# Attention-probability and quantized-activation transposes moved from the tensor engine to sync-queue DMA, with a deeper software pipeline

A Trainium2 kernel in raw Bass for eight cores, reviewed for correctness before it was run.

## The reference

~~~python
import numpy as np
import jax
import jax.numpy as jnp
def _softmax(x, axis=-1):
    return jax.nn.softmax(x, axis=axis)
def _gelu(x):
    return jax.nn.gelu(x, approximate=True)
def _silu(x):
    return jax.nn.silu(x)
def _sigmoid(x):
    return jax.nn.sigmoid(x)
def _layernorm(x, axis=-1, eps=1e-5):
    m = jnp.mean(x, axis=axis, keepdims=True)
    v = jnp.var(x, axis=axis, keepdims=True)
    return (x - m) / jnp.sqrt(v + eps)
def _scatter_add(tgt, idx, src, axis=0):
    return tgt.at[idx].add(src)
def _segment_sum(src, seg, n):
    return jax.ops.segment_sum(src, seg, n)
kernel_name = 'mk_seq_preln_d1_jaxref_1024_ff8b7b'
def setup_inputs(seed: int = 0):
    np.random.seed(seed)
    _w = jnp.asarray
    def _L0_attn_setup():
        import jax, jax.numpy as jnp
        import numpy as np
        D = 1024
        key = jax.random.key(seed)
        k0, k1, k2, k3 = jax.random.split(key, 4)
        x = jax.random.normal(k0, (4, 2048, D), dtype=jnp.float32)
        Wk = jax.random.normal(k1, (D, D), dtype=jnp.float32) * 0.02
        Wq = jax.random.normal(k2, (D, D), dtype=jnp.float32) * 0.02
        Wv = jax.random.normal(k3, (D, D), dtype=jnp.float32) * 0.02
        return {'x': x, 'Wk': Wk, 'Wq': Wq, 'Wv': Wv}
    _L0_attn_in = _L0_attn_setup()
    def _L0_ffn_setup():
        import jax, jax.numpy as jnp
        import numpy as np
        B, S, IN, OUT = (4, 8192, 1024, 1024)
        EPS = 1e-06
        def _xla_quantized_matmul(x2d, weight_q, weight_scale):
            amax = jnp.max(jnp.abs(x2d), axis=-1, keepdims=True)
            x_scale = jnp.maximum(amax, EPS) / 127.0
            x_q = jnp.clip(jnp.round(x2d / x_scale), -128, 127).astype(jnp.int8)
            acc = jax.lax.dot_general(x_q, weight_q, (((1,), (1,)), ((), ())), preferred_element_type=jnp.int32)
            return acc.astype(jnp.float32) * x_scale * weight_scale[None, :]
        key = jax.random.key(seed)
        k1, k2, k3, k4 = jax.random.split(key, 4)
        x = jax.random.normal(k1, (B, S, IN), dtype=jnp.float32)
        weight_q = jax.random.randint(k2, (OUT, IN), -128, 128, dtype=jnp.int32).astype(jnp.int8)
        weight_scale = jax.random.uniform(k3, (OUT,), dtype=jnp.float32, minval=0.001, maxval=0.01)
        bias = jax.random.normal(k4, (OUT,), dtype=jnp.float32) * 0.01
        return {'x': x, 'weight_q': weight_q, 'weight_scale': weight_scale, 'bias': bias}
    _L0_ffn_in = _L0_ffn_setup()
    _d = {
        "L0_attn_x": _L0_attn_in["x"],
        "L0_attn_Wk": _L0_attn_in["Wk"],
        "L0_attn_Wq": _L0_attn_in["Wq"],
        "L0_attn_Wv": _L0_attn_in["Wv"],
        "L0_ffn_weight_q": _L0_ffn_in["weight_q"],
        "L0_ffn_weight_scale": _L0_ffn_in["weight_scale"],
        "L0_ffn_bias": _L0_ffn_in["bias"],
    }
    _x0 = _d["L0_attn_x"]
    _d["L0_attn_x"] = jax.random.normal(jax.random.fold_in(jax.random.key(seed), 1), (8, 2048, 1024), dtype=_x0.dtype)
    del _x0
    return _d
def reference(L0_attn_x, L0_attn_Wk, L0_attn_Wq, L0_attn_Wv, L0_ffn_weight_q, L0_ffn_weight_scale, L0_ffn_bias):
    def _L0_attn_ref(x, Wk, Wq, Wv):
        import jax, jax.numpy as jnp
        import numpy as np
        D = 1024
        K = x @ Wk
        Q = x @ Wq
        V = x @ Wv
        N = Q.shape[-2]
        d = K.shape[-1]
        scores = jnp.einsum('bnd,bmd->bnm', Q, K) / jnp.sqrt(jnp.float32(d))
        causal = jnp.tril(jnp.ones((N, N), dtype=bool))
        scores = jnp.where(causal[None, :, :], scores, -jnp.inf)
        attn = jax.nn.softmax(scores, axis=-1)
        return attn @ V
    def _L0_ffn_ref(x, weight_q, weight_scale, bias):
        import jax, jax.numpy as jnp
        import numpy as np
        B, S, IN, OUT = (4, 8192, 1024, 1024)
        EPS = 1e-06
        def _xla_quantized_matmul(x2d, weight_q, weight_scale):
            amax = jnp.max(jnp.abs(x2d), axis=-1, keepdims=True)
            x_scale = jnp.maximum(amax, EPS) / 127.0
            x_q = jnp.clip(jnp.round(x2d / x_scale), -128, 127).astype(jnp.int8)
            acc = jax.lax.dot_general(x_q, weight_q, (((1,), (1,)), ((), ())), preferred_element_type=jnp.int32)
            return acc.astype(jnp.float32) * x_scale * weight_scale[None, :]
        orig_shape = x.shape
        x2d = x.reshape(-1, orig_shape[-1])
        out = _xla_quantized_matmul(x2d, weight_q, weight_scale)
        out = out.reshape(*orig_shape[:-1], out.shape[-1])
        out = out + bias
        return out
    x = L0_attn_x
    x = x + _L0_attn_ref(_layernorm(x, axis=-1), L0_attn_Wk, L0_attn_Wq, L0_attn_Wv)
    x = x + _L0_ffn_ref(_layernorm(x, axis=-1), L0_ffn_weight_q, L0_ffn_weight_scale, L0_ffn_bias)
    return x
~~~

## The kernel before

This version passed the check below.

~~~python
import numpy as np
import ml_dtypes
from contextlib import ExitStack
import concourse.bass as bass
import concourse.mybir as mybir
from concourse.bass_utils import run_bass_kernel_spmd
F32 = mybir.dt.float32
BF16 = mybir.dt.bfloat16
I8 = mybir.dt.int8
AF = mybir.ActivationFunctionType
ALU = mybir.AluOpType
AX = mybir.AxisListType
S, D = 2048, 1024
NT = S // 128
KC = D // 128
C_RND = 12582912.0
NEG_MASK = -1.0e30
LN_EPS = 1e-5
Q_EPS = 1e-6
NQB = 6
NV = 2 * NT
NM = 2 * KC
NQ = 4 * KC
N_GROUPS = NV + NM + NQ
NX = 6
ORDER = [t for z in range(NT // 2) for t in (NT - 1 - z, z)]
LAG = 3
SEMS = (
    "d_ident", "d_wqt", "d_mask", "d_wsb", "d_bb",
    "d_wv0", "d_wv1", "d_wv2", "d_wv3", "d_wq0", "d_wq1", "d_wq2", "d_wq3",
    "d_wk0", "d_wk1", "d_wk2", "d_wk3",
    "d_x0", "d_x1", "d_x2", "d_x3", "d_x4", "d_x5",
    "d_xr0", "d_xr1", "d_y0", "d_y1",
    "s_eps", "s_bn", "s_stat", "s_ln", "s_rstd", "s_xn",
    "s_trx", "s_xnT", "s_grp", "s_evV", "s_evW",
    "s_sc", "s_max", "s_bias", "s_exp", "s_lsum", "s_linv",
    "s_trA", "s_AT", "s_av", "s_x1", "s_x1b",
    "s_bn2", "s_stat2", "s_negm2", "s_ln2", "s_rstd2", "s_nmr2", "s_xn1",
    "s_amax", "s_xsc", "s_inv", "s_xqf", "s_rnd", "s_trq", "s_xqT",
    "s_ffn", "s_t2", "s_out",
)
def build_nc():
    nc = bass.Bass("TRN2", target_bir_lowering=False,
                   dynamic_dma_scratch_size=8192)
    x_h = nc.dram_tensor("x", [S, D], F32, kind="ExternalInput").ap()
    wqT_h = nc.dram_tensor("wqT", [D, D], F32, kind="ExternalInput").ap()
    wkT_h = nc.dram_tensor("wkT", [D, D], F32, kind="ExternalInput").ap()
    wv_h = nc.dram_tensor("wv", [D, D], F32, kind="ExternalInput").ap()
    wqt_h = nc.dram_tensor("wqt", [D, D], I8, kind="ExternalInput").ap()
    wsb_h = nc.dram_tensor("wsb", [128, D], F32, kind="ExternalInput").ap()
    bb_h = nc.dram_tensor("bb", [128, D], F32, kind="ExternalInput").ap()
    mask_h = nc.dram_tensor("mask", [128, 128], BF16, kind="ExternalInput").ap()
    ident_h = nc.dram_tensor("ident", [128, 128], BF16, kind="ExternalInput").ap()
    y_h = nc.dram_tensor("y", [S, D], F32, kind="ExternalOutput").ap()
    off = [(nc.sbuf_base + 31) & ~31]
    def at(name, shape, dtype):
        nbytes = int(np.prod(shape[1:])) * mybir.dt.size(dtype)
        nbytes = (nbytes + 31) & ~31
        h = nc.alloc_sbuf_tensor_at(name, shape, dtype, offset=off[0])
        off[0] += nbytes
        return h
    junk = at("junk_sb", [128, D], BF16)
    ident = at("ident_sb", [128, 128], BF16)
    mask = at("mask_sb", [128, 128], BF16)
    st1 = [at(f"st1_{i}", [128, 32], F32) for i in range(4)]
    eps = at("eps", [128, 8], F32)
    st3 = [at(f"st3_{i}", [128, 32], F32) for i in range(6)]
    wsb = at("wsb_sb", [128, D], F32)
    bb = at("bb_sb", [128, D], F32)
    xr = [at(f"xr{i}", [128, D], F32) for i in range(2)]
    xnT = at("xnT", [128, KC * S], BF16)
    Vt = at("Vt", [128, NT * D], BF16)
    R = off[0]
    wqTs = at("wqT_sb", [128, KC * D], BF16)
    wkTs = at("wkT_sb", [128, KC * D], BF16)
    off[0] = R
    QT = at("QT", [128, KC * S], BF16)
    R = off[0]
    wvs = at("wv_sb", [128, KC * D], BF16)
    off[0] = R
    wqt = at("wqt_sb", [128, KC * D], BF16)
    R = off[0]
    Wm = at("Wm", [128, KC * D], BF16)
    xbuf = [at(f"xbuf{i}", [128, D], F32) for i in range(NX)]
    xnbuf = [at(f"xnbuf{i}", [128, D], BF16) for i in range(3)]
    p12_top = off[0]
    off[0] = R
    A_sb = at("A_sb", [128, S], BF16)
    AT_sb = at("AT_sb", [128, S], BF16)
    x1 = [at(f"x1_{i}", [128, D], F32) for i in range(2)]
    x1b = [at(f"x1b{i}", [128, D], F32) for i in range(3)]
    xn1 = at("xn1", [128, D], F32)
    xqf = at("xqf", [128, D], F32)
    xq = [at(f"xq{i}", [128, D], BF16) for i in range(2)]
    xqT = at("xqT", [128, D], BF16)
    t2 = at("t2", [128, D], F32)
    outf = [at(f"outf{i}", [128, D], F32) for i in range(2)]
    top = max(off[0], p12_top)
    assert top <= nc.sbuf_top, f"SBUF overflow: {top} > {nc.sbuf_top}"
    nc.sbuf_base = top
    psBF = nc.alloc_psum_tensor("psBF", [128, 2048], BF16)
    psF1 = nc.alloc_psum_tensor("psF1", [128, 1024], F32)
    psF2 = nc.alloc_psum_tensor("psF2", [128, 1024], F32)
    psF3 = nc.alloc_psum_tensor("psF3", [128, 1024], F32)
    def psT(par):
        return psBF[:, par * 1024:(par + 1) * 1024]
    def psQ(b):
        t_ = (psF1, psF2, psF3)[b // 2]
        return t_[:, (b % 2) * 512:(b % 2 + 1) * 512]
    psS = (psF1, psF2)
    psAT = [psBF[:, 0:1024], psBF[:, 1024:2048]]
    psMM = psF3
    groups = [("v", t, sl) for t in range(NT) for sl in range(2)]
    groups += [("m", ac, sl) for ac in range(KC) for sl in range(2)]
    groups += [("q", c, b4) for b4 in range(4) for c in range(KC)]
    def grp_dst(kind, c, b4):
        if kind == "v":
            return Vt[:, c * D + b4 * 512: c * D + (b4 + 1) * 512]
        if kind == "m":
            return Wm[:, c * D + b4 * 512: c * D + (b4 + 1) * 512]
        return QT[:, c * S + b4 * 512: c * S + (b4 + 1) * 512]
    def grp_ops(kind, c, b4, kc):
        if kind == "v":
            return (xnT[:, kc * S + c * 128: kc * S + (c + 1) * 128],
                    wvs[:, kc * D + b4 * 512: kc * D + (b4 + 1) * 512])
        if kind == "m":
            return (wqTs[:, kc * D + c * 128: kc * D + (c + 1) * 128],
                    wkTs[:, kc * D + b4 * 512: kc * D + (b4 + 1) * 512])
        return (Wm[:, kc * D + c * 128: kc * D + (c + 1) * 128],
                xnT[:, kc * S + b4 * 512: kc * S + (b4 + 1) * 512])
    def halves(i):
        nch = ORDER[i] + 1
        return [(lo, min(lo + 8, nch)) for lo in range(0, nch, 8)]
    def nhalf(i):
        return sum(len(halves(n)) for n in range(i + 1))
    def half_left(i, k):
        for n in range(i - 1, -1, -1):
            if len(halves(n)) > k:
                return nhalf(n - 1) + k + 1
        return 0
    def wide(i):
        return sum(len(halves(n)) == 2 for n in range(i + 1))
    with ExitStack() as ctx:
        e = ctx.enter_context
        sem = {s: e(nc.semaphore(s)) for s in SEMS}
        def wait(eng, name, n):
            if n > 0:
                eng.wait_ge(sem[name], n)
        def wait_x(eng, t):
            eng.wait_ge(sem[f"d_x{t % NX}"], 16 * (t // NX + 1))
        def sync_program(sy):
            sy.dma_start(ident[:], ident_h).then_inc(sem["d_ident"], 16)
            for t in range(NT):
                if 3 <= t <= 6:
                    sy.wait_ge(sem[f"d_wv{t - 3}"], 16)
                if t >= NX:
                    sy.wait_ge(sem["s_xn"], t - NX + 1)
                sy.dma_start(xbuf[t % NX][:], x_h[t * 128:(t + 1) * 128, :]).then_inc(
                    sem[f"d_x{t % NX}"], 16)
            sy.dma_start(mask[:], mask_h).then_inc(sem["d_mask"], 16)
            sy.dma_start(wsb[:], wsb_h).then_inc(sem["d_wsb"], 16)
            sy.dma_start(bb[:], bb_h).then_inc(sem["d_bb"], 16)
            for it in range(NT + LAG):
                i, j = it, it - LAG
                if i < NT:
                    ti = ORDER[i]
                    if i >= 2:
                        sy.wait_ge(sem["s_x1"], 2 * (i - 1))
                    sy.dma_start(xr[i % 2][:], x_h[ti * 128:(ti + 1) * 128, :]).then_inc(
                        sem[f"d_xr{i % 2}"], 16)
                if j >= 0:
                    tj = ORDER[j]
                    sy.wait_ge(sem["s_out"], j + 1)
                    sy.dma_start(y_h[tj * 128:(tj + 1) * 128, :], outf[j % 2][:]).then_inc(
                        sem[f"d_y{j % 2}"], 16)
            sy.wait_ge(sem["d_y0"], 16 * (NT // 2))
            sy.wait_ge(sem["d_y1"], 16 * (NT // 2))
        def gpsimd_program(g):
            def load_pair(w_sb, w_dram, p, name):
                g.dma_start(
                    w_sb[:, 2 * p * D:(2 * p + 2) * D].rearrange("p (c d) -> p c d", d=D),
                    w_dram[p * 256:(p + 1) * 256, :].rearrange("(c p) d -> p c d", p=128)
                ).then_inc(sem[name], 16)
            for p in range(4):
                load_pair(wvs, wv_h, p, f"d_wv{p}")
            for p in range(4):
                load_pair(wqTs, wqT_h, p, f"d_wq{p}")
                load_pair(wkTs, wkT_h, p, f"d_wk{p}")
            g.wait_ge(sem["s_grp"], NV)
            g.dma_start(wqt[:].rearrange("p (c d) -> p c d", d=D),
                        wqt_h.rearrange("(c p) d -> p c d", p=128)).then_inc(sem["d_wqt"], 16)
            g.wait_ge(sem["s_grp"], N_GROUPS)
            g.wait_ge(sem["d_bb"], 16)
            for it in range(NT + LAG):
                h, j = it - 1, it - LAG
                if 0 <= h < NT:
                    g.wait_ge(sem["s_x1"], 2 * (h + 1))
                    if h >= 3:
                        g.wait_ge(sem["s_out"], h - 2)
                    g.tensor_add(x1b[h % 3][:], x1[h % 2][:], bb[:]).then_inc(sem["s_x1b"], 1)
                if j >= 0:
                    g.wait_ge(sem["s_t2"], 2 * (j + 1))
                    g.wait_ge(sem["s_x1b"], j + 1)
                    if j >= 2:
                        g.wait_ge(sem[f"d_y{j % 2}"], 16 * (j // 2))
                    g.tensor_add(outf[j % 2][:], t2[:], x1b[j % 3][:]).then_inc(sem["s_out"], 1)
        def tensor_program(te):
            def transposes(t):
                if t == 0:
                    te.wait_ge(sem["d_ident"], 16)
                te.wait_ge(sem["s_xn"], t + 1)
                wait(te, "s_xnT", t - 1)
                for c in range(KC):
                    ins = te.transpose(psT(t % 2)[:, c * 128:(c + 1) * 128],
                                       xnbuf[t % 3][:, c * 128:(c + 1) * 128], ident[:])
                ins.then_inc(sem["s_trx"], 1)
            def bank_free(g):
                if g >= NQB:
                    if g - NQB < NV:
                        te.wait_ge(sem["s_evV"], g - NQB + 1)
                    else:
                        te.wait_ge(sem["s_evW"], g - NQB - NV + 1)
            def group(g):
                bank_free(g)
                for kc in range(KC):
                    lhsT, rhs = grp_ops(*groups[g], kc)
                    ins = te.matmul(psQ(g % NQB), lhsT, rhs, start=(kc == 0),
                                    stop=(kc == KC - 1))
                ins.then_inc(sem["s_grp"], 1)
            def six_groups(g0, names):
                for kc in range(KC):
                    if g0 == 0 and kc == 6:
                        transposes(3)
                    if kc % 2 == 0:
                        for name in names:
                            te.wait_ge(sem[f"{name}{kc // 2}"], 16)
                    for g in range(g0, g0 + NQB):
                        if kc == 0:
                            bank_free(g)
                        lhsT, rhs = grp_ops(*groups[g], kc)
                        ins = te.matmul(psQ(g % NQB), lhsT, rhs, start=(kc == 0),
                                        stop=(kc == KC - 1))
                        if kc == KC - 1:
                            ins.then_inc(sem["s_grp"], 1)
            for t in range(3):
                transposes(t)
            te.wait_ge(sem["s_xnT"], 3)
            six_groups(0, ["d_wv"])
            for t in range(3, NT):
                if t + 1 < NT:
                    transposes(t + 1)
                te.wait_ge(sem["s_xnT"], t + 1)
                group(2 * t)
                group(2 * t + 1)
            six_groups(NV, ["d_wq", "d_wk"])
            for g in range(NV + NQB, NV + NM):
                group(g)
            te.wait_ge(sem["s_evW"], NM)
            for g in range(NV + NM, N_GROUPS):
                group(g)
            def scores(i):
                ti = ORDER[i]
                for k, (lo, hi) in enumerate(halves(i)):
                    wait(te, "s_exp", half_left(i, k))
                    nb = (hi - lo) * 128
                    for kc in range(KC):
                        for b in range(0, nb, 512):
                            n = min(512, nb - b)
                            masked = lo + (b + n) // 128 == ti + 1
                            c0 = kc * S + lo * 128 + b
                            ins = te.matmul(psS[k][:, b:b + n],
                                            QT[:, kc * S + ti * 128: kc * S + (ti + 1) * 128],
                                            xnT[:, c0:c0 + n], start=(kc == 0),
                                            stop=(kc == KC - 1 and not masked))
                    if hi == ti + 1:
                        ins = te.matmul(psS[k][:, nb - 128:nb], ident[:], mask[:],
                                        start=False, stop=True)
                    ins.then_inc(sem["s_sc"], 1)
            def transpose_q(j):
                te.wait_ge(sem["s_rnd"], j + 1)
                te.wait_ge(sem["s_AT"], nhalf(min(j + LAG - 2, NT - 2)) + 1)
                wait(te, "s_xqT", j)
                for c in range(KC):
                    ins = te.transpose(psAT[0][:, c * 128:(c + 1) * 128],
                                       xq[j % 2][:, c * 128:(c + 1) * 128], ident[:])
                ins.then_inc(sem["s_trq"], 1)
            def attend(h):
                nch = ORDER[h] + 1
                te.wait_ge(sem["s_AT"], nhalf(h - 1) + 1)
                for sl in range(2):
                    wait(te, "s_t2", 2 * (h - LAG + 1) + sl - 1)
                    for jj in range(nch):
                        if jj == 8 and sl == 0:
                            te.wait_ge(sem["s_AT"], nhalf(h))
                        ins = te.matmul(psMM[:, sl * 512:(sl + 1) * 512],
                                        AT_sb[:, jj * 128:(jj + 1) * 128],
                                        Vt[:, jj * D + sl * 512: jj * D + (sl + 1) * 512],
                                        start=(jj == 0), stop=(jj == nch - 1))
                    ins.then_inc(sem["s_av"], 1)
            def feed_forward(j):
                te.wait_ge(sem["s_xqT"], j + 1)
                for sl in range(2):
                    if j + LAG - 1 < NT:
                        te.wait_ge(sem["s_x1"], 2 * (j + LAG - 1) + sl + 1)
                    else:
                        te.wait_ge(sem["s_t2"], 2 * (j - 1) + sl + 1)
                    for kc in range(KC):
                        ins = te.matmul(psMM[:, sl * 512:(sl + 1) * 512],
                                        xqT[:, kc * 128:(kc + 1) * 128],
                                        wqt[:, kc * D + sl * 512: kc * D + (sl + 1) * 512],
                                        start=(kc == 0), stop=(kc == KC - 1))
                    ins.then_inc(sem["s_ffn"], 1)
            def transpose_a(i):
                for k, (lo, hi) in enumerate(halves(i)):
                    te.wait_ge(sem["s_exp"], nhalf(i - 1) + k + 1)
                    if k == 0:
                        wait(te, "s_xqT", i - LAG + 1)
                    wait(te, "s_AT", half_left(i, k))
                    for jj in range(lo, hi):
                        ins = te.transpose(psAT[k][:, (jj - lo) * 128:(jj - lo + 1) * 128],
                                           A_sb[:, jj * 128:(jj + 1) * 128], ident[:])
                    ins.then_inc(sem["s_trA"], 1)
            te.wait_ge(sem["s_evW"], NM + NQ)
            te.wait_ge(sem["d_mask"], 16)
            te.wait_ge(sem["d_wqt"], 16)
            for it in range(NT + LAG):
                i, h, j = it, it - 1, it - LAG
                if i < NT:
                    scores(i)
                if j >= 0:
                    transpose_q(j)
                if 0 <= h < NT:
                    attend(h)
                if j >= 0:
                    feed_forward(j)
                if i < NT:
                    transpose_a(i)
        def vector_program(v):
            v.memset(eps[:, 0:1], LN_EPS).then_inc(sem["s_eps"], 1)
            def stats(t):
                stt = st1[t % 4]
                wait_x(v, t)
                for k in range(2):
                    v.bn_stats(stt[:, 6 * k:6 * k + 6],
                               xbuf[t % NX][:, k * 512:(k + 1) * 512]).then_inc(sem["s_bn"], 1)
                v.wait_ge(sem["s_bn"], 2 * t + 2)
                v.bn_aggr(stt[:, 12:14], stt[:, 0:12]).then_inc(sem["s_stat"], 1)
            def normalize(t):
                stt = st1[t % 4]
                v.wait_ge(sem["s_rstd"], t + 1)
                wait(v, "s_trx", t - 2)
                v.tensor_scalar(xnbuf[t % 3][:], xbuf[t % NX][:], stt[:, 12:13], stt[:, 17:18],
                                ALU.subtract, ALU.mult).then_inc(sem["s_xn"], 1)
            def copy_out(t):
                v.wait_ge(sem["s_trx"], t + 1)
                v.tensor_copy(
                    xnT[:].rearrange("p (c s) -> p c s", s=S)[:, :, t * 128:(t + 1) * 128],
                    psBF[:].rearrange("p (q c u) -> p q c u", q=2, u=128)[:, t % 2]
                ).then_inc(sem["s_xnT"], 1)
            stats(0)
            normalize(0)
            for t in range(1, NT):
                if t == 3:
                    copy_out(2)
                stats(t)
                if t != 3:
                    copy_out(t - 1)
                normalize(t)
            copy_out(NT - 1)
            for n, (kind, c, b4) in enumerate(groups[NV:]):
                v.wait_ge(sem["s_grp"], NV + n + 1)
                v.tensor_copy(grp_dst(kind, c, b4), psQ((NV + n) % NQB)).then_inc(sem["s_evW"], 1)
            def row_max(i):
                stt = st3[i % 6]
                hv = halves(i)
                for k, (lo, hi) in enumerate(hv):
                    v.wait_ge(sem["s_sc"], nhalf(i - 1) + k + 1)
                    v.reduce_max(stt[:, k:k + 1], psS[k][:, 0:(hi - lo) * 128],
                                 axis=AX.X).then_inc(sem["s_max"], 1)
                v.wait_ge(sem["s_max"], nhalf(i))
                if len(hv) == 2:
                    v.tensor_scalar(stt[:, 2:3], stt[:, 0:1], stt[:, 1:2], -1.0 / 32.0,
                                    ALU.max, ALU.mult).then_inc(sem["s_bias"], 1)
                else:
                    v.tensor_scalar(stt[:, 2:3], stt[:, 0:1], -1.0 / 32.0, None,
                                    ALU.mult).then_inc(sem["s_bias"], 1)
            def row_sum(i):
                stt = st3[i % 6]
                v.wait_ge(sem["s_exp"], nhalf(i))
                if len(halves(i)) == 2:
                    v.tensor_scalar(stt[:, 4:5], stt[:, 4:5], stt[:, 5:6], None,
                                    ALU.add).then_inc(sem["s_lsum"], 1)
                    v.wait_ge(sem["s_lsum"], wide(i))
                v.reciprocal(stt[:, 6:7], stt[:, 4:5]).then_inc(sem["s_linv"], 1)
            def round_rows(m):
                v.wait_ge(sem["s_xqf"], m + 1)
                wait(v, "s_trq", m - 1)
                v.tensor_scalar(xq[m % 2][:], xqf[:], C_RND, C_RND,
                                ALU.add, ALU.subtract).then_inc(sem["s_rnd"], 1)
            def residual(h):
                hst = st3[h % 6]
                v.wait_ge(sem[f"d_xr{h % 2}"], 16 * (h // 2 + 1))
                v.wait_ge(sem["s_linv"], h + 1)
                wait(v, "s_x1b", h - 1)
                wait(v, "s_xn1", h - 1)
                for sl in range(2):
                    cols = slice(sl * 512, (sl + 1) * 512)
                    v.wait_ge(sem["s_av"], 2 * h + sl + 1)
                    v.scalar_tensor_tensor(x1[h % 2][:, cols], psMM[:, cols], hst[:, 6:7],
                                           xr[h % 2][:, cols], ALU.mult,
                                           ALU.add).then_inc(sem["s_x1"], 1)
                for sl in range(2):
                    v.wait_ge(sem["s_x1"], 2 * h + sl + 1)
                    v.bn_stats(hst[:, 8 + 6 * sl:14 + 6 * sl],
                               x1[h % 2][:, sl * 512:(sl + 1) * 512]).then_inc(sem["s_bn2"], 1)
                v.wait_ge(sem["s_bn2"], 2 * h + 2)
                v.bn_aggr(hst[:, 20:22], hst[:, 8:20]).then_inc(sem["s_stat2"], 1)
                v.wait_ge(sem["s_stat2"], h + 1)
                v.tensor_scalar(hst[:, 22:23], hst[:, 20:21], -1.0, None,
                                ALU.mult).then_inc(sem["s_negm2"], 1)
            def scale_out(j):
                v.wait_ge(sem["d_wsb"], 16)
                wait(v, "s_out", j)
                for sl in range(2):
                    cols = slice(sl * 512, (sl + 1) * 512)
                    v.wait_ge(sem["s_ffn"], 2 * j + sl + 1)
                    v.scalar_tensor_tensor(t2[:, cols], psMM[:, cols], st3[j % 6][:, 27:28],
                                           wsb[:, cols], ALU.mult,
                                           ALU.mult).then_inc(sem["s_t2"], 1)
            def quant_scale(h):
                hst = st3[h % 6]
                v.wait_ge(sem["s_xn1"], h + 1)
                v.reduce_max(hst[:, 26:27], xn1[:], axis=AX.X,
                             apply_absolute_value=True).then_inc(sem["s_amax"], 1)
                v.wait_ge(sem["s_amax"], h + 1)
                v.tensor_scalar(hst[:, 27:28], hst[:, 26:27], Q_EPS, 1.0 / 127.0,
                                ALU.max, ALU.mult).then_inc(sem["s_xsc"], 1)
                v.wait_ge(sem["s_xsc"], h + 1)
                v.reciprocal(hst[:, 28:29], hst[:, 27:28]).then_inc(sem["s_inv"], 1)
            for it in range(NT + LAG):
                i, h, m, j = it, it - 1, it - 2, it - LAG
                if i < NT:
                    row_max(i)
                if 0 <= m < NT:
                    round_rows(m)
                if 0 <= h < NT:
                    residual(h)
                if i < NT:
                    row_sum(i)
                if j >= 0:
                    scale_out(j)
                if 0 <= h < NT:
                    quant_scale(h)
        def scalar_program(s):
            s.wait_ge(sem["s_eps"], 1)
            s.activation(eps[:, 1:2], eps[:, 0:1], AF.Exp)
            def rstd(t):
                stt = st1[t % 4]
                s.wait_ge(sem["s_stat"], t + 1)
                s.activation(stt[:, 16:17], stt[:, 13:14], AF.Ln,
                             bias=eps[:, 0:1]).then_inc(sem["s_ln"], 1)
                s.wait_ge(sem["s_ln"], t + 1)
                s.activation(stt[:, 17:18], stt[:, 16:17], AF.Exp,
                             scale=-0.5).then_inc(sem["s_rstd"], 1)
            def copy_values(t):
                for g in (2 * t, 2 * t + 1):
                    s.wait_ge(sem["s_grp"], g + 1)
                    s.copy(grp_dst(*groups[g]), psQ(g % NQB)).then_inc(sem["s_evV"], 1)
            for t in range(6):
                rstd(t)
            for t in range(NT):
                copy_values(t)
                if t + 6 < NT:
                    rstd(t + 6)
            def copy_at(i):
                for k, (lo, hi) in enumerate(halves(i)):
                    s.wait_ge(sem["s_trA"], nhalf(i - 1) + k + 1)
                    wait(s, "s_av", 2 * i)
                    s.copy(AT_sb[:, lo * 128:hi * 128],
                           psAT[k][:, 0:(hi - lo) * 128]).then_inc(sem["s_AT"], 1)
            def scale_rows(m):
                s.wait_ge(sem["s_inv"], m + 1)
                wait(s, "s_rnd", m)
                s.activation(xqf[:], xn1[:], AF.Identity,
                             scale=st3[m % 6][:, 28:29]).then_inc(sem["s_xqf"], 1)
            def copy_xqt(j):
                s.wait_ge(sem["s_trq"], j + 1)
                wait(s, "s_ffn", 2 * j)
                s.copy(xqT[:], psAT[0][:, 0:1024]).then_inc(sem["s_xqT"], 1)
            def exps(i):
                stt = st3[i % 6]
                s.wait_ge(sem["s_bias"], i + 1)
                wait(s, "s_trA", nhalf(i - 1))
                for k, (lo, hi) in enumerate(halves(i)):
                    s.activation(A_sb[:, lo * 128:hi * 128], psS[k][:, 0:(hi - lo) * 128],
                                 AF.Exp, scale=1.0 / 32.0, bias=stt[:, 2:3],
                                 accum_out=stt[:, 4 + k:5 + k]).then_inc(sem["s_exp"], 1)
            def normalize2(h):
                hst = st3[h % 6]
                s.wait_ge(sem["s_stat2"], h + 1)
                s.activation(hst[:, 23:24], hst[:, 21:22], AF.Ln,
                             bias=eps[:, 0:1]).then_inc(sem["s_ln2"], 1)
                s.wait_ge(sem["s_ln2"], h + 1)
                s.activation(hst[:, 24:25], hst[:, 23:24], AF.Exp,
                             scale=-0.5).then_inc(sem["s_rstd2"], 1)
                s.wait_ge(sem["s_rstd2"], h + 1)
                s.wait_ge(sem["s_negm2"], h + 1)
                s.activation(hst[:, 25:26], hst[:, 22:23], AF.Identity,
                             scale=hst[:, 24:25]).then_inc(sem["s_nmr2"], 1)
                s.wait_ge(sem["s_nmr2"], h + 1)
                wait(s, "s_xqf", h)
                s.activation(xn1[:], x1[h % 2][:], AF.Identity, scale=hst[:, 24:25],
                             bias=hst[:, 25:26]).then_inc(sem["s_xn1"], 1)
            for it in range(NT + LAG):
                i, h, m, j = it, it - 1, it - 2, it - LAG
                if 0 <= h < NT:
                    copy_at(h)
                if 0 <= m < NT:
                    scale_rows(m)
                if j >= 0:
                    copy_xqt(j)
                if i < NT:
                    exps(i)
                if 0 <= h < NT:
                    normalize2(h)
        block = e(nc.Block())
        block.sync(sync_program)
        block.gpsimd(gpsimd_program)
        block.tensor(tensor_program)
        block.vector(vector_program)
        block.scalar(scalar_program)
    return nc
_NC_CACHE = None
def _get_nc():
    global _NC_CACHE
    if _NC_CACHE is None:
        _NC_CACHE = build_nc()
    return _NC_CACHE
def kernel(L0_attn_x, L0_attn_Wk, L0_attn_Wq, L0_attn_Wv,
           L0_ffn_weight_q, L0_ffn_weight_scale, L0_ffn_bias):
    x = np.ascontiguousarray(np.asarray(L0_attn_x, dtype=np.float32))
    wkT = np.ascontiguousarray(np.asarray(L0_attn_Wk, dtype=np.float32).T)
    wqT = np.ascontiguousarray(np.asarray(L0_attn_Wq, dtype=np.float32).T)
    wv = np.ascontiguousarray(np.asarray(L0_attn_Wv, dtype=np.float32))
    wqt = np.ascontiguousarray(np.asarray(L0_ffn_weight_q).T)
    wsb = np.ascontiguousarray(np.broadcast_to(
        np.asarray(L0_ffn_weight_scale, dtype=np.float32)[None, :], (128, D)))
    bb = np.ascontiguousarray(np.broadcast_to(
        np.asarray(L0_ffn_bias, dtype=np.float32)[None, :], (128, D)))
    r = np.arange(128)
    mask = np.where(r[:, None] >= r[None, :], 0.0, NEG_MASK).astype(ml_dtypes.bfloat16)
    ident = np.eye(128).astype(ml_dtypes.bfloat16)
    nc = _get_nc()
    in_maps = [dict(x=x[b], wqT=wqT, wkT=wkT, wv=wv, wqt=wqt,
                    wsb=wsb, bb=bb, mask=mask, ident=ident) for b in range(8)]
    res = run_bass_kernel_spmd(nc, in_maps, core_ids=list(range(8)))
    out = np.stack([np.asarray(res.results[b]["y"]) for b in range(8)], axis=0)
    return out.astype(np.float32)
~~~

## The change

The change takes the PE transposes of the softmax rows and of the quantized rows, with their PSUM copies on the scalar engine, off the compute engines. `dma_start_transpose` on the sync queue does both jobs instead. `A_sb`, `AT_sb` and `xqT` become double buffers, `x1b` gets a fourth slot, and attention and the feed-forward run two and four trips behind the scores so that DMA latency is hidden. The PSUM freed by the transposes becomes a separate fp32 accumulator `psFF` for the feed-forward, so it no longer shares `psMM` with attention.

~~~diff
--- before.py
+++ after.py
@@ -23,21 +23,22 @@
 NQ = 4 * KC
 N_GROUPS = NV + NM + NQ
 NX = 6
 ORDER = [t for z in range(NT // 2) for t in (NT - 1 - z, z)]
-LAG = 3
+LAGA = 2
+LAG = 4
 SEMS = (
     "d_ident", "d_wqt", "d_mask", "d_wsb", "d_bb",
     "d_wv0", "d_wv1", "d_wv2", "d_wv3", "d_wq0", "d_wq1", "d_wq2", "d_wq3",
     "d_wk0", "d_wk1", "d_wk2", "d_wk3",
     "d_x0", "d_x1", "d_x2", "d_x3", "d_x4", "d_x5",
-    "d_xr0", "d_xr1", "d_y0", "d_y1",
+    "d_xr0", "d_xr1", "d_y0", "d_y1", "d_AT0", "d_AT1", "d_xqT0", "d_xqT1",
     "s_eps", "s_bn", "s_stat", "s_ln", "s_rstd", "s_xn",
     "s_trx", "s_xnT", "s_grp", "s_evV", "s_evW",
     "s_sc", "s_max", "s_bias", "s_exp", "s_lsum", "s_linv",
-    "s_trA", "s_AT", "s_av", "s_x1", "s_x1b",
+    "s_av", "s_x1", "s_x1b",
     "s_bn2", "s_stat2", "s_negm2", "s_ln2", "s_rstd2", "s_nmr2", "s_xn1",
-    "s_amax", "s_xsc", "s_inv", "s_xqf", "s_rnd", "s_trq", "s_xqT",
+    "s_amax", "s_xsc", "s_inv", "s_xqf", "s_rnd",
     "s_ffn", "s_t2", "s_out",
 )
 def build_nc():
     nc = bass.Bass("TRN2", target_bir_lowering=False,
@@ -84,16 +85,16 @@
     xbuf = [at(f"xbuf{i}", [128, D], F32) for i in range(NX)]
     xnbuf = [at(f"xnbuf{i}", [128, D], BF16) for i in range(3)]
     p12_top = off[0]
     off[0] = R
-    A_sb = at("A_sb", [128, S], BF16)
-    AT_sb = at("AT_sb", [128, S], BF16)
+    A_sb = [at(f"A_sb{i}", [128, S], BF16) for i in range(2)]
+    AT_sb = [at(f"AT_sb{i}", [128, NT, 128], BF16) for i in range(2)]
     x1 = [at(f"x1_{i}", [128, D], F32) for i in range(2)]
-    x1b = [at(f"x1b{i}", [128, D], F32) for i in range(3)]
+    x1b = [at(f"x1b{i}", [128, D], F32) for i in range(4)]
     xn1 = at("xn1", [128, D], F32)
     xqf = at("xqf", [128, D], F32)
     xq = [at(f"xq{i}", [128, D], BF16) for i in range(2)]
-    xqT = at("xqT", [128, D], BF16)
+    xqT = [at(f"xqT{i}", [128, KC, 128], BF16) for i in range(2)]
     t2 = at("t2", [128, D], F32)
     outf = [at(f"outf{i}", [128, D], F32) for i in range(2)]
     top = max(off[0], p12_top)
     assert top <= nc.sbuf_top, f"SBUF overflow: {top} > {nc.sbuf_top}"
@@ -107,10 +108,10 @@
     def psQ(b):
         t_ = (psF1, psF2, psF3)[b // 2]
         return t_[:, (b % 2) * 512:(b % 2 + 1) * 512]
     psS = (psF1, psF2)
-    psAT = [psBF[:, 0:1024], psBF[:, 1024:2048]]
     psMM = psF3
+    psFF = psBF[:].bitcast(F32)
     groups = [("v", t, sl) for t in range(NT) for sl in range(2)]
     groups += [("m", ac, sl) for ac in range(KC) for sl in range(2)]
     groups += [("q", c, b4) for b4 in range(4) for c in range(KC)]
     def grp_dst(kind, c, b4):
@@ -159,21 +160,35 @@
                     sem[f"d_x{t % NX}"], 16)
             sy.dma_start(mask[:], mask_h).then_inc(sem["d_mask"], 16)
             sy.dma_start(wsb[:], wsb_h).then_inc(sem["d_wsb"], 16)
             sy.dma_start(bb[:], bb_h).then_inc(sem["d_bb"], 16)
-            for it in range(NT + LAG):
-                i, j = it, it - LAG
-                if i < NT:
-                    ti = ORDER[i]
-                    if i >= 2:
-                        sy.wait_ge(sem["s_x1"], 2 * (i - 1))
-                    sy.dma_start(xr[i % 2][:], x_h[ti * 128:(ti + 1) * 128, :]).then_inc(
-                        sem[f"d_xr{i % 2}"], 16)
+            for it in range(NT + LAG + 1):
+                i, r, m, j = it, it - 1, it - LAGA - 1, it - LAG - 1
+                if 0 <= r < NT:
+                    tr = ORDER[r]
+                    if r >= 2:
+                        sy.wait_ge(sem["s_x1"], 2 * (r - 1))
+                    sy.dma_start(xr[r % 2][:], x_h[tr * 128:(tr + 1) * 128, :]).then_inc(
+                        sem[f"d_xr{r % 2}"], 16)
+                if 0 <= m < NT:
+                    sy.wait_ge(sem["s_rnd"], m + 1)
+                    if m >= 2:
+                        sy.wait_ge(sem["s_ffn"], 2 * (m - 1))
+                    sy.dma_start_transpose(xqT[m % 2][:], xq[m % 2][:]).then_inc(
+                        sem[f"d_xqT{m % 2}"], 16)
                 if j >= 0:
                     tj = ORDER[j]
                     sy.wait_ge(sem["s_out"], j + 1)
                     sy.dma_start(y_h[tj * 128:(tj + 1) * 128, :], outf[j % 2][:]).then_inc(
                         sem[f"d_y{j % 2}"], 16)
+                if i < NT:
+                    nch = ORDER[i] + 1
+                    sy.wait_ge(sem["s_exp"], nhalf(i))
+                    if i >= 2:
+                        sy.wait_ge(sem["s_av"], 2 * (i - 1))
+                    sy.dma_start_transpose(AT_sb[i % 2][:, 0:nch, :],
+                                           A_sb[i % 2][:, 0:nch * 128]).then_inc(
+                        sem[f"d_AT{i % 2}"], 16)
             sy.wait_ge(sem["d_y0"], 16 * (NT // 2))
             sy.wait_ge(sem["d_y1"], 16 * (NT // 2))
         def gpsimd_program(g):
             def load_pair(w_sb, w_dram, p, name):
@@ -191,20 +206,20 @@
                         wqt_h.rearrange("(c p) d -> p c d", p=128)).then_inc(sem["d_wqt"], 16)
             g.wait_ge(sem["s_grp"], N_GROUPS)
             g.wait_ge(sem["d_bb"], 16)
             for it in range(NT + LAG):
-                h, j = it - 1, it - LAG
+                h, j = it - LAGA, it - LAG
                 if 0 <= h < NT:
                     g.wait_ge(sem["s_x1"], 2 * (h + 1))
-                    if h >= 3:
-                        g.wait_ge(sem["s_out"], h - 2)
-                    g.tensor_add(x1b[h % 3][:], x1[h % 2][:], bb[:]).then_inc(sem["s_x1b"], 1)
+                    if h >= 4:
+                        g.wait_ge(sem["s_out"], h - 3)
+                    g.tensor_add(x1b[h % 4][:], x1[h % 2][:], bb[:]).then_inc(sem["s_x1b"], 1)
                 if j >= 0:
                     g.wait_ge(sem["s_t2"], 2 * (j + 1))
                     g.wait_ge(sem["s_x1b"], j + 1)
                     if j >= 2:
                         g.wait_ge(sem[f"d_y{j % 2}"], 16 * (j // 2))
-                    g.tensor_add(outf[j % 2][:], t2[:], x1b[j % 3][:]).then_inc(sem["s_out"], 1)
+                    g.tensor_add(outf[j % 2][:], t2[:], x1b[j % 4][:]).then_inc(sem["s_out"], 1)
         def tensor_program(te):
             def transposes(t):
                 if t == 0:
                     te.wait_ge(sem["d_ident"], 16)
@@ -275,67 +290,40 @@
                     if hi == ti + 1:
                         ins = te.matmul(psS[k][:, nb - 128:nb], ident[:], mask[:],
                                         start=False, stop=True)
                     ins.then_inc(sem["s_sc"], 1)
-            def transpose_q(j):
-                te.wait_ge(sem["s_rnd"], j + 1)
-                te.wait_ge(sem["s_AT"], nhalf(min(j + LAG - 2, NT - 2)) + 1)
-                wait(te, "s_xqT", j)
-                for c in range(KC):
-                    ins = te.transpose(psAT[0][:, c * 128:(c + 1) * 128],
-                                       xq[j % 2][:, c * 128:(c + 1) * 128], ident[:])
-                ins.then_inc(sem["s_trq"], 1)
             def attend(h):
                 nch = ORDER[h] + 1
-                te.wait_ge(sem["s_AT"], nhalf(h - 1) + 1)
+                te.wait_ge(sem[f"d_AT{h % 2}"], 16 * (h // 2 + 1))
                 for sl in range(2):
-                    wait(te, "s_t2", 2 * (h - LAG + 1) + sl - 1)
+                    wait(te, "s_x1", 2 * (h - 1) + sl + 1)
                     for jj in range(nch):
-                        if jj == 8 and sl == 0:
-                            te.wait_ge(sem["s_AT"], nhalf(h))
                         ins = te.matmul(psMM[:, sl * 512:(sl + 1) * 512],
-                                        AT_sb[:, jj * 128:(jj + 1) * 128],
+                                        AT_sb[h % 2][:, jj, :],
                                         Vt[:, jj * D + sl * 512: jj * D + (sl + 1) * 512],
                                         start=(jj == 0), stop=(jj == nch - 1))
                     ins.then_inc(sem["s_av"], 1)
             def feed_forward(j):
-                te.wait_ge(sem["s_xqT"], j + 1)
+                te.wait_ge(sem[f"d_xqT{j % 2}"], 16 * (j // 2 + 1))
                 for sl in range(2):
-                    if j + LAG - 1 < NT:
-                        te.wait_ge(sem["s_x1"], 2 * (j + LAG - 1) + sl + 1)
-                    else:
-                        te.wait_ge(sem["s_t2"], 2 * (j - 1) + sl + 1)
+                    wait(te, "s_t2", 2 * (j - 1) + sl + 1)
                     for kc in range(KC):
-                        ins = te.matmul(psMM[:, sl * 512:(sl + 1) * 512],
-                                        xqT[:, kc * 128:(kc + 1) * 128],
+                        ins = te.matmul(psFF[:, sl * 512:(sl + 1) * 512],
+                                        xqT[j % 2][:, kc, :],
                                         wqt[:, kc * D + sl * 512: kc * D + (sl + 1) * 512],
                                         start=(kc == 0), stop=(kc == KC - 1))
                     ins.then_inc(sem["s_ffn"], 1)
-            def transpose_a(i):
-                for k, (lo, hi) in enumerate(halves(i)):
-                    te.wait_ge(sem["s_exp"], nhalf(i - 1) + k + 1)
-                    if k == 0:
-                        wait(te, "s_xqT", i - LAG + 1)
-                    wait(te, "s_AT", half_left(i, k))
-                    for jj in range(lo, hi):
-                        ins = te.transpose(psAT[k][:, (jj - lo) * 128:(jj - lo + 1) * 128],
-                                           A_sb[:, jj * 128:(jj + 1) * 128], ident[:])
-                    ins.then_inc(sem["s_trA"], 1)
             te.wait_ge(sem["s_evW"], NM + NQ)
             te.wait_ge(sem["d_mask"], 16)
             te.wait_ge(sem["d_wqt"], 16)
             for it in range(NT + LAG):
-                i, h, j = it, it - 1, it - LAG
+                i, h, j = it, it - LAGA, it - LAG
                 if i < NT:
                     scores(i)
-                if j >= 0:
-                    transpose_q(j)
                 if 0 <= h < NT:
                     attend(h)
                 if j >= 0:
                     feed_forward(j)
-                if i < NT:
-                    transpose_a(i)
         def vector_program(v):
             v.memset(eps[:, 0:1], LN_EPS).then_inc(sem["s_eps"], 1)
             def stats(t):
                 stt = st1[t % 4]
@@ -393,9 +381,10 @@
                     v.wait_ge(sem["s_lsum"], wide(i))
                 v.reciprocal(stt[:, 6:7], stt[:, 4:5]).then_inc(sem["s_linv"], 1)
             def round_rows(m):
                 v.wait_ge(sem["s_xqf"], m + 1)
-                wait(v, "s_trq", m - 1)
+                if m >= 2:
+                    v.wait_ge(sem[f"d_xqT{m % 2}"], 16 * (m // 2))
                 v.tensor_scalar(xq[m % 2][:], xqf[:], C_RND, C_RND,
                                 ALU.add, ALU.subtract).then_inc(sem["s_rnd"], 1)
             def residual(h):
                 hst = st3[h % 6]
@@ -423,9 +412,9 @@
                 wait(v, "s_out", j)
                 for sl in range(2):
                     cols = slice(sl * 512, (sl + 1) * 512)
                     v.wait_ge(sem["s_ffn"], 2 * j + sl + 1)
-                    v.scalar_tensor_tensor(t2[:, cols], psMM[:, cols], st3[j % 6][:, 27:28],
+                    v.scalar_tensor_tensor(t2[:, cols], psFF[:, cols], st3[j % 6][:, 27:28],
                                            wsb[:, cols], ALU.mult,
                                            ALU.mult).then_inc(sem["s_t2"], 1)
             def quant_scale(h):
                 hst = st3[h % 6]
@@ -437,9 +426,9 @@
                                 ALU.max, ALU.mult).then_inc(sem["s_xsc"], 1)
                 v.wait_ge(sem["s_xsc"], h + 1)
                 v.reciprocal(hst[:, 28:29], hst[:, 27:28]).then_inc(sem["s_inv"], 1)
             for it in range(NT + LAG):
-                i, h, m, j = it, it - 1, it - 2, it - LAG
+                i, h, m, j = it, it - LAGA, it - LAGA - 1, it - LAG
                 if i < NT:
                     row_max(i)
                 if 0 <= m < NT:
                     round_rows(m)
@@ -471,29 +460,20 @@
             for t in range(NT):
                 copy_values(t)
                 if t + 6 < NT:
                     rstd(t + 6)
-            def copy_at(i):
-                for k, (lo, hi) in enumerate(halves(i)):
-                    s.wait_ge(sem["s_trA"], nhalf(i - 1) + k + 1)
-                    wait(s, "s_av", 2 * i)
-                    s.copy(AT_sb[:, lo * 128:hi * 128],
-                           psAT[k][:, 0:(hi - lo) * 128]).then_inc(sem["s_AT"], 1)
             def scale_rows(m):
                 s.wait_ge(sem["s_inv"], m + 1)
                 wait(s, "s_rnd", m)
                 s.activation(xqf[:], xn1[:], AF.Identity,
                              scale=st3[m % 6][:, 28:29]).then_inc(sem["s_xqf"], 1)
-            def copy_xqt(j):
-                s.wait_ge(sem["s_trq"], j + 1)
-                wait(s, "s_ffn", 2 * j)
-                s.copy(xqT[:], psAT[0][:, 0:1024]).then_inc(sem["s_xqT"], 1)
             def exps(i):
                 stt = st3[i % 6]
                 s.wait_ge(sem["s_bias"], i + 1)
-                wait(s, "s_trA", nhalf(i - 1))
+                if i >= 2:
+                    s.wait_ge(sem[f"d_AT{i % 2}"], 16 * (i // 2))
                 for k, (lo, hi) in enumerate(halves(i)):
-                    s.activation(A_sb[:, lo * 128:hi * 128], psS[k][:, 0:(hi - lo) * 128],
+                    s.activation(A_sb[i % 2][:, lo * 128:hi * 128], psS[k][:, 0:(hi - lo) * 128],
                                  AF.Exp, scale=1.0 / 32.0, bias=stt[:, 2:3],
                                  accum_out=stt[:, 4 + k:5 + k]).then_inc(sem["s_exp"], 1)
             def normalize2(h):
                 hst = st3[h % 6]
@@ -511,15 +491,11 @@
                 wait(s, "s_xqf", h)
                 s.activation(xn1[:], x1[h % 2][:], AF.Identity, scale=hst[:, 24:25],
                              bias=hst[:, 25:26]).then_inc(sem["s_xn1"], 1)
             for it in range(NT + LAG):
-                i, h, m, j = it, it - 1, it - 2, it - LAG
-                if 0 <= h < NT:
-                    copy_at(h)
+                i, h, m = it, it - LAGA, it - LAGA - 1
                 if 0 <= m < NT:
                     scale_rows(m)
-                if j >= 0:
-                    copy_xqt(j)
                 if i < NT:
                     exps(i)
                 if 0 <= h < NT:
                     normalize2(h)
~~~

## The check

The check is the build for the chip, then a run in the instruction-level simulator with its race detector on. The run must end, and the outputs must be finite and agree with the reference within bounds. The ways it can end:

A. it passes
B. a data race: two accesses to the same memory (SBUF, PSUM or DRAM) that nothing orders, a PSUM bank conflict among them
C. a semaphore race: a wait that different increments can meet, or an increment or clear that is not ordered with a wait and can change what the wait sees
D. deadlock or hang: instructions wait on each other for ever, whether the build finds the cycle, the simulator stops, or the run times out
E. NaN or inf turns up in an output or on the way
F. wrong values: finite, but they differ from the reference by more than the check allows
G. a read of memory that was never written or still holds another tile's data, or an access out of bounds
H. the build refuses the kernel: no space, an operand or instruction that the hardware rules do not allow, or a check of the builder such as low-precision accumulation
I. the chip stops the program with an error

## The review, before the run

**A_sb / AT_sb.** `exps(i)` overwrites `A_sb[i % 2]` only after `d_AT{i%2} >= 16*(i//2)`, so transpose i-2 has finished reading. The sync queue waits for `s_exp >= nhalf(i)`, which covers both halves. It also waits for `s_av >= 2*(i-1)`, so attend(i-2) is finished before its `AT_sb` slot is rewritten. `attend(h)` waits for `16 * (h // 2 + 1)`. Only columns 0 to nch*128 are written, transposed and read, so no stale column enters.

**xq / xqT.** `round_rows(m)` waits for `16 * (m // 2)`, which is transpose m-2. The DMA waits for `s_rnd >= m+1` and `s_ffn >= 2*(m-1)`, so feed-forward m-2 is done. `feed_forward(j)` waits for its own count. Safe.

**DMA semaphores.** AT(i+2) needs exps(i+2) and attend(i), which are the two waiters on AT(i). xqT(m+2) likewise needs round_rows(m+2) and feed_forward(m). No two DMAs in flight share a counter. `d_xr` and `d_y` keep the same property.

**PSUM.** `psBF` is 4 KiB per partition, two banks, so `psFF` has 1024 fp32 columns and each `sl` half fills one bank. The last phase-1 reader is `copy_out(15)` on the vector engine. PE's wait for `s_evW >= NM + NQ` comes after it. `feed_forward` waits for `2*(j-1)+sl+1` on `s_t2`; `attend` waits for the same form on `s_x1`. Both protect the bank about to be overwritten. `psS` still uses `half_left`. Each bank's group has its own `start`.

**Other buffers.**
- `x1b[h % 4]` waits for `s_out >= h-3`, so outf(h-4) has read it.
- `x1[h % 2]` waits for `s_x1b` and `s_xn1` at h-1, covering h-2.
- `xr` waits for `s_x1 >= 2*(r-1)`.
- `outf` waits for store j-2, and `t2` waits for `s_out >= j`.
- `st3` has six slots; the latest reader, `scale_out(j)`, runs at trip j+4, before reuse at j+6.

**Deadlock.**
- On trip `it`, PE runs scores(it), attend(it-2), ff(it-4).
- The vector engine runs row_max(it), round(it-3), residual(it-2), row_sum(it), scale_out(it-4), quant(it-2).
- Scalar runs scale_rows(it-3), exps(it), normalize2(it-2).
- Sync runs xr(it-1), xqT(it-3), y(it-5), AT(it).
- AT(it) waits for attend(it-2), which needs only AT(it-2), residual(it-3) and scores(it).
- xqT(it-3) needs round_rows(it-3) and ff(it-5).
- residual(it-2) needs xr(it-2), issued a trip earlier.
- No edge points forward. Sync's 21 trips reach xqT(15) at 18 and y(15) at 20, so the final `16 * (NT // 2)` waits are met.

**Space.** Shared buffers end at 134944 bytes. The tail grows from 55296 to 69632, giving a top of 204576 plus the base. The Trainium skill's SBUF page gives about 208 KiB (212992) with a 16 KiB scratch, and this kernel reserves only 8 KiB. It fits. All four A/AT buffers overlay `Wm`, whose last PE reads precede scores(0).

**Transpose rules.** The skill's DMA page asks for HWDGE, a 2-byte dtype, an SBUF destination, partitions in multiples of 16 and 32-byte alignment. bf16, 128 partitions and 32-byte offsets satisfy these. Every transpose comes from SP, so there is one transposing stream and the two-stream corruption does not arise.

**Least trusted.** Two calls rest on the builder alone. The first is `dma_start_transpose(AT_sb[i % 2][:, 0:nch, :], A_sb[i % 2][:, 0:nch * 128])`, including nch = 1. It must accept an SBUF source and a three-dimensional destination and produce out[p, c, q] = in[q, c*128+p]. A different block order would give wrong values. The second is `psBF[:].bitcast(F32)`, which must halve the last dimension. The slot shapes match the natural convention, and the matmul slices `AT_sb[h % 2][:, jj, :]` and `xqT[j % 2][:, kc, :]` agree with it. Numerics are otherwise unchanged, since a transpose moves bf16 bits exactly.

Chances: A 71%, B 4%, C 2%, D 3%, E 1%, F 5%, G 2%, H 11%, I 1%.

Forecast: A

## The result

The version passed the check. It also gave the right result on a Trainium2 chip.

## Why

The version passed the check and gave the right result on a chip. No run with a part left out is shown, so the ordering below is read from the code, and each slip named is "not run".

**The block layout of the DMA transposes.** `AT_sb[i % 2][:, 0:nch, :]` receives `A_sb[i % 2][:, 0:nch * 128]`, and `attend` uses `AT_sb[h % 2][:, jj, :]` as the stationary operand for key block `jj`. The result is right only if slot `[p, c, q]` holds element `[q, c*128+p]`. `xqT` relies on the same rule. Correct outputs confirm it, and they also show that the builder accepts an SBUF source, a three-dimensional destination and `nch = 1`, which `ORDER` reaches at i = 1. Another block order would have paired probabilities with the wrong rows of `Vt`, giving finite wrong values.

**Reuse of `A_sb` and `AT_sb`.** `exps(i)` waits for `16 * (i // 2)` on `d_AT{i%2}`, so transpose i-2 has left its source before that source is overwritten. The sync queue waits for `s_exp >= nhalf(i)` before reading and for `s_av >= 2 * (i - 1)` before writing, so attend(i-2) has finished with the destination. `attend(h)` waits for `16 * (h // 2 + 1)`. Without the `+ 1`, it could read the slot before its DMA has landed.

**DMA counters.** Each parity has its own semaphore. Transpose i+2 waits for exps(i+2) and attend(i), and both of those first wait for transpose i. Two of these DMAs therefore never add to one counter at once. One shared counter for both parities would have let increments from different DMAs meet one wait.

**`xq` and `xqT`.** `round_rows(m)` waits for transpose m-2 through `16 * (m // 2)`. The transpose waits for `s_rnd >= m + 1` and `s_ffn >= 2 * (m - 1)`.

**`psFF`.** It is `psBF[:].bitcast(F32)`, two banks of 512 fp32 columns. The earlier readers, the `copy_out` calls, are finished because the tensor engine has already passed `te.wait_ge(sem["s_xnT"], t + 1)` with t = 15. Within the main loop, `wait(te, "s_t2", 2 * (j - 1) + sl + 1)` holds each half until `scale_out(j-1)` has read that half. A threshold one lower would let a matmul write a bank that the vector engine may still be reading. In that loop `psMM` now belongs to attention alone and is held the same way by `s_x1`.

**Progress.** On sync, AT(it) stands last in trip `it`, behind xqT(it-3) and y(it-5).
- y(it-5) needs outf(it-5), which gpsimd and the vector engine reach in their trip it-1.
- xqT(it-3) needs round_rows(it-3), which comes after row_max(it) in vector trip `it`.
- AT(it) needs exps(it), which follows row_max(it), and attend(it-2), which follows scores(it) in tensor trip `it` and waits for AT(it-2) and residual(it-3).

None of these waits for AT(it) itself. Had its `s_av` wait been `2 * (i + 1)`, AT(i) would wait for attend(i), which waits for AT(i).

**Not settled.** The value of `nc.sbuf_base` is not shown, so the remaining space is known only from the build's success. No timing is shown, so the gain from moving the transposes is unknown. The fourth `x1b` slot looks like slack by count: the distance between the add and its use is still two trips, as before. Three slots were not run with these lags.

## On a chip

The Trainium skill's page on DMA bandwidth and descriptors reports silent corruption when two descriptor streams transpose at once. In this code every DMA transpose is issued from the sync queue, so there is one such stream, and the chip run shown gave the right result. That run says nothing about speed, and how often it was repeated is not shown.

## The review in hindsight

The forecast was right. The step that decided it was working out the waits slot by slot: "AT(i+2) needs exps(i+2) and attend(i), which are the two waiters on AT(i)". That closes both the buffer reuse and the shared-counter question for `A_sb` and `AT_sb`. The trip table for four of the engines, which left out gpsimd, then supported the deadlock answer.

The two calls named as least trusted, the three-dimensional transpose destination and the `bitcast`, could not be proved from the code; the review put H at 11% and F at 5% overall. The result shows that both do what the matmul slices need.

One argument was less direct than it could have been. For the last phase-1 read of `psBF` the review cites the `s_evW` wait, which leans on the order of the vector engine's instructions. The tensor engine's wait on `s_xnT` with t = 15 orders that read directly. The conclusion is the same.

## What to carry to other kernels

When a transpose moves from the tensor engine to DMA, check the source and the destination as two separate reuse problems: the next writer of the source must wait for the DMA, and the DMA must wait for the last reader of the old destination. Give each in-flight slot its own semaphore, and show that the next DMA on it cannot start before the waiters on the previous one have passed. Keep all DMA transposes on one issuing queue, and check that the block order of the destination matches the slices the consumer reads.
